# A change to a kernel

A Trainium2 kernel in raw Bass. Each change is traced through the code before it is run; then its result is given, and at the end why.

## The inputs

From the reference program:

~~~python
kernel_name = 'mk_decoder_postln_d1_seqx_r4_3ec612'
~~~

The reference program's inputs, by name, type and shape:

~~~text
x: float32 [8, 256, 256]
ctx_1024: float32 [8, 256, 256]
L0_attn_w_qkv: float32 [256, 768]
L0_attn_b_qkv: float32 [768]
L0_attn_w_proj: float32 [256, 256]
L0_attn_b_proj: float32 [256]
L0_xattn_Wq: float32 [256, 256]
L0_xattn_Wk: float32 [256, 256]
L0_xattn_Wv: float32 [256, 256]
L0_xattn_gru_wih: float32 [768, 256]
L0_xattn_gru_whh: float32 [768, 256]
L0_xattn_gru_bih: float32 [768]
L0_xattn_gru_bhh: float32 [768]
L0_xattn_slot_norm_w: float32 [256]
L0_xattn_input_norm_w: float32 [256]
L0_ffn_expert_sel: float32 [16, 256]
L0_ffn_keys: float32 [16, 256, 64]
L0_ffn_values: float32 [16, 64, 256]
L0_ffn_route_scale: float32 [1]
~~~

## The kernel

This version passes the check below. Parts that the changes do not touch are left out, as marked.

~~~python
from contextlib import ExitStack
import concourse.bass as bass
from concourse import mybir
F32, F32R, BF16 = mybir.dt.float32, mybir.dt.float32r, mybir.dt.bfloat16
ALU = mybir.AluOpType
ACT = mybir.ActivationFunctionType
AX = mybir.AxisListType
B, T, D = 8, 256, 256
P = 128
H, DH = 16, 16
NT = T // P
NC = D // P
G3 = 3 * D
NE, EH, TOPK = 16, 64, 4
NH = NE * EH // P
ITERS = 3
PAIRS = B // 2
# ... lines 18 to 28 left out
EXPERT_LINKS = 2 * 11
EXPERT_LINKS_BEFORE = 9
def due(per, i, k, back=0, step=1):
    return (i * per + (1 - back) * per + k) * step
# ... lines 33 to 37 left out
def decoder_layer(nc, x, xT, ctx, w_qkv, w_proj, wq, wk, wv, wihT, whhT, eselT, keys, values, cols, lines, out):
    stack = ExitStack()
    with stack:
        def sb(name, shape, dt=F32, where=stack):
            return where.enter_context(nc.sbuf_tensor(name, shape, dt))
# ... lines 43 to 168 left out
        std2 = sb("std2", [P, 2, NT], where=s2)
# ... lines 170 to 213 left out
        uu_ok, uT_mm = event("uu_ok", 2), event("uT_mm", 2)
        var2, rstd2, x2_ok = event("var2", 2), event("rstd2", 2), event("x2_ok", 2)
        xf_ok = event("xf_ok", 2)
        tT_mm, tT_hi, tT_lo = event("tT_mm", 2), event("tT_hi", 2), event("tT_lo", 2)
        lg_mm, lg_ok, lT_mm, lx_ok = event("lg_mm", 2), event("lg_ok", 2), event("lT_mm", 2), event("lx_ok", 2)
# ... lines 219 to 225 left out
        links = [0]
        def next_link():
            links[0] += 1
            return links[0]
# ... lines 230 to 237 left out
        def beside(quad, third):
            period, place = divmod(quad, 8)
            work = []
            for name, per, first in BESIDE.get((place, third), ()):
                low, high = BOUNDS[name]
                if low <= per * period + first < high:
                    work.append((name, per * period + first))
# ... lines 245 to 248 left out
            for third in range(3):
                for name, n in beside(quad, third):
                    for part in range(2 if name == "yT" else 1):
                        b = 6 + turn % 2
                        BESIDE_BANK[name, n, part], BESIDE_FREE[name, n, part] = b, freed[b]
                        freed[b] = {"neg": (neg_ok, n + 1), "k": (k_lo, n + 1), "q": (q_lo, n + 1), "v": (v_ok, n + 1),
                                    "yT": (yn_ok, 2 * n + part + 1), "y": (y_lo, n + 1), "pr": (u1_ok, n + 1),
                                    "x1T": (x1T_ok, n + 1)}[name]
                        turn += 1
        def context(j):
            cT, kT, *vg = ((0, 1, 3, 2, 0), (1, 3, 2, 4, 5))[j]
            jobs = [(("cT", j), cT, cT_lo, 2, 2 + j + 1), (("kT", j), kT, kT_lo, 2, 2 + j + 1)]
            return jobs + [(("vg", 3 * j + g), vg[g], vg_lo, 6, 6 + 3 * j + g + 1) for g in range(3)]
        def front(u):
            return [(("ss", u), 0, ms_ok, UNITS, u + 1), (("sc", u), 3, sc_ok, UNITS, u + 1), (("rb", u), 1, rb_ok, UNITS, u + 1)]
        def mid(u):
            return [(("r", u), 4, r_ok, UNITS, u + 1), (("z", u), 5, zt_ok, UNITS, u + 1), (("hn", u), 6, g_ok, UNITS, u + 1),
                    (("tt", u), 2, tt_ok, UNITS, u + 1)]
        def back(u):
            return [(("xn", u), 7, np_ok, UNITS, u + 1)]
        jobs2 = mid(0)
        for u in range(UNITS):
            jobs2 += (front(u + 1) if u + 1 < UNITS else []) + back(u)
            jobs2 += context(0)[:1] if u == 4 else []
            jobs2 += mid(u + 1) if u + 1 < UNITS else []
            jobs2 += context(0)[1:] + context(1)[:1] if u == 4 else []
        jobs2 += context(1)[1:2] + [(("uT", 0), 0, x2_ok, 2, 1)] + context(1)[2:]
        jobs2 += [(("uT", 1), 6, x2_ok, 2, 2)] + front(UNITS)
        BANK2 = {job[0]: job[1] for job in jobs2}
        FIRST_BANK = {("cT", 0): (0, max_ok, 3 * QUADS), ("kT", 0): (1, max_ok, 3 * QUADS),
                      ("vg", 0): (0, cT_lo, due(2, -1, 3)), ("vg", 1): (1, kT_lo, due(2, -1, 3)),
                      ("vg", 2): (0, vg_lo, due(6, -1, 7)), ("cT", 1): (1, vg_lo, due(6, -1, 8)),
                      ("kT", 1): (0, vg_lo, due(6, -1, 9)), ("vg", 3): (1, cT_lo, due(2, -1, 4)),
                      ("vg", 4): (0, kT_lo, due(2, -1, 4)), ("vg", 5): (1, vg_lo, due(6, -1, 10)),
                      ("ss", UNITS): (2, exp_ok, 3 * QUADS), ("sc", UNITS): (3, exp_ok, 3 * QUADS),
# ... lines 284 to 294 stand in the diff
        for name, n in EXPERT_ORDER:
            b, signal, per = {"tT": (n, tT_lo, 2), "lg": (n, lg_ok, 2), "lT": (n, lx_ok, 2), "gT": (n, gT_lo, 2),
                              "h": (4 + n % 2, h_relu, 8), "gb": (6 + n % 2, h_ok, 8), "half": (2 + n, u3_ok, 2), "o": (2 + n, u3_ok, 2)}[name]
            jobs3.append(((name, n), b, signal, per, n + 1 + (per if (name, n) in AHEAD else 0)))
        def bank_free(jobs, i, key, final=False):
            at = [job[0] for job in jobs].index(key)
            b = jobs[at][1]
            before = [job for job in jobs[:at] if job[1] == b and not (final and job[4] > job[3])]
            last = [job for job in jobs if job[1] == b][-1]
            _, _, signal, per, k = before[-1] if before else last
            return b, signal, due(per, i, k, back=0 if before else 1)
        def split3(pe, dst, left, right, first, last):
            for n, (a, b) in enumerate(PASSES):
                mm = pe.matmul(dst, left(a), right(b), start=first and n == 0, stop=last and n == 2,
                               skip_group_check=True)
            return mm
        def transpose4(pe, b, src):
            for c in range(2):
                for t in range(2):
                    mm = pe.transpose(halves(b)[:, c, t * P:(t + 1) * P], src(t, c), ident[:, :])
            return mm
        VG_ROWS = (((0, 2, 0),), ((0, 1, 0), (1, 1, 1)), ((0, 2, 1),))
        def f32(ap):
            return ap.bitcast(F32)
        block = stack.enter_context(nc.Block())
        @block.sync
        def _(sp):
            def rows(w, n):
                return w.rearrange("(c p) n -> p c n", p=P)
            def load_x(n):
                after(sp, u1_ok, n - 1)
                sp.dma_start(x_in[:, n % 2, :, :], x[n, :, :].rearrange("(t p) d -> p t d", p=P)).then_inc(x_arr[n % 2], 16)
            def load_xT(pair):
                after(sp, xT_lo, 2 * pair)
                sp.dma_start(xT_in[:, :, :], rows(xT[pair, :, :], NC)).then_inc(xT_arr, 16)
# ... lines 330 to 345 left out
            def operands(n, half):
                sp.wait_ge(rows_out[n % 2], 16 * 6 * (n // 2 + 1))
                after(sp, t_mm, 3 * (4 * (n - 2) + 2 * half + 2))
                pairs = slice(4 * half, 4 * half + 4)
                for e in range(2):
                    sp.dma_start(f32(q_op[48 * e:48 * e + 48, n % 2, e, pairs, :]).rearrange("p q t -> p (q t)"),
                                 q_rows[n, :, :, :].rearrange("(s e) r w -> e r s w", e=2)[e, :, 2 * half:2 * half + 2, :]
                                 ).then_inc(ops_in[n % 2][half], 16)
                sp.dma_start(f32(k_op[0:K_ROWS, n % 2, pairs, :]).rearrange("p q t -> p (q t)"),
                             k_rows[n, :, :, :].rearrange("(s e) r w -> (e r) s w", e=2)[:, 2 * half:2 * half + 2, :]
                             ).then_inc(ops_in[n % 2][half], 16)
            def maxima(hh):
                n, half = hh // 2, hh % 2
                sp.wait_ge(neg_ok, hh + 1)
                for e in range(2):
                    sp.dma_start(f32(q_op[K_ROWS:K_ROWS + 1, n % 2, e, 4 * half:4 * half + 4, :]),
# ... lines 362 to 385 left out
            for quad in QUADS_AND_TAIL:
# ... lines 387 to 393 left out
                if place == 0:
                    if 1 <= 2 * period + 1 < B:
                        operands(2 * period + 1, 1)
                    if 1 <= period + 1 < PAIRS:
# ... lines 398 to 401 left out
                elif place == 1 and 1 <= period + 1 < PAIRS:
# ... lines 403 to 411 left out
                elif place == 6:
# ... lines 413 to 415 left out
                    if 2 <= period + 3 < PAIRS:
# ... lines 417 to 429 left out
            with sp.Fori(1, PAIRS) as i:
                load_context(i)
            with sp.Fori(0, PAIRS) as i:
# ... lines 433 to 436 left out
            for j in range(2):
                sp.wait_ge(stored[j], 16 * (PAIRS + 1))
        @block.gpsimd
        def _(pool):
# ... lines 441 to 464 left out
            def rstd(i, var, ev, std, k, slot):
                pool.wait_ge(var, due(2, i, k))
                pool.tensor_tensor(std[:, 1, :], std[:, 0, :], half_neg[:, :], ALU.pow).then_inc(ev, 1)
# ... lines 468 to 508 left out
            for quad in QUADS_AND_TAIL:
                period, place = divmod(quad, 8)
                if place == 5 and 1 <= period + 2 < PAIRS:
# ... lines 512 to 518 left out
                if place == 5 and 1 <= period + 2 < PAIRS:
# ... lines 520 to 538 left out
            pool.tensor_copy(spread[:, :, :], spread32[:, :, :]).then_inc(consts, 1)
            def cross(i, last=False):
                def attn_lo(u):
                    j = u % 2
                    pool.wait_ge(at_hi, due(UNITS, i, u + 1))
                    pool.tensor_tensor(attn_hl[:, j, LO, :, :], attn[:, j, :, :],
                                                    f32(attn_hl[:, j, HI, :, :]), ALU.subtract).then_inc(at_lo, 1)
                for u in range(UNITS):
                    if u + 1 < UNITS:
                        slot_norm(i, u + 1)
                    attn_lo(u)
                    if u < UNITS - 2:
                        j = u % 2
                        pool.wait_ge(sl_hi, due(6, i, 2 + u + 1))
                        pool.tensor_tensor(slots_hl[:, j, LO, :, :], slots[:, j, :, :],
                                                        f32(slots_hl[:, j, HI, :, :]), ALU.subtract).then_inc(sl_lo, 1)
                    if u == 3 and not last:
                        context_scale(i)
                    if last and u < 4:
                        part, staged = ((keys_hl, st_keys), (values_hl, st_values))[u // 2]
                        half = slice(u % 2 * (NC if u < 2 else NH) // 2, (u % 2 + 1) * (NC if u < 2 else NH) // 2)
                        pool.wait_ge(ffn_hi, u + 1)
                        pool.tensor_tensor(part[:, LO, half, :], staged[:, half, :], f32(part[:, HI, half, :]), ALU.subtract).then_inc(ffn_lo, 1)
                if not last:
                    next_slots_lo(i, 0)
                    rstd(i, var2, rstd2, std2, 1, 0)
                    next_slots_lo(i, 1)
                    slot_norm(i, UNITS)
                    rstd(i, var2, rstd2, std2, 2, 1)
            with pool.Fori(0, PAIRS - 1) as i:
                cross(i)
            cross(PAIRS - 1, last=True)
            def experts(i, first=False):
                for j in range(2):
                    for g in range(4):
                        n = 4 * j + g
                        pool.wait_ge(h_hi, due(8, i, n + 1))
                        pool.tensor_tensor(hid_hl[:, j, LO, 2 * g:2 * g + 2, :], hid[:, g, :, :],
                                           f32(hid_hl[:, j, HI, 2 * g:2 * g + 2, :]), ALU.subtract).then_inc(h_lo, 1)
                        if first and n < 2:
                            rstd(PAIRS - 1, var2, rstd2, std2, n + 1, n)
                for j in range(2):
                    rstd(i, var3, rstd3, std3, j + 1, j)
            experts(0, True)
            with pool.Fori(1, PAIRS) as i:
                experts(i)
        @block.scalar
        def _(act):
            def copy(dst, src, **kw):
                return act.activation(dst, src, ACT.Copy, **kw)
            act.wait_ge(consts, 1)
            copy(warm[:, :], mean_col[:, :])
            def text_hi(piece):
                pair, c = divmod(piece, 2)
                act.wait_ge(xT_arr, 16 * (pair + 1))
                after(act, v_mm, 2 * pair)
                copy(xT_hl[:, HI, c, :], xT_in[:, c, :]).then_inc(xT_hi, 1)
            def operand_hi(n, mm, hl, bias, hi, b):
                pair, c = divmod(n, 2)
                act.wait_ge(mm, n + 1)
                for batch in range(2):
                    after(act, rows_out[batch], 16 * 6 * pair)
                act.activation(hl[:, HI, :, c, :], halves(b), ACT.Identity, bias=bias).then_inc(hi, 1)
            def queries_hi(n, b):
                operand_hi(n, q_mm, q_hl, bq_col[:, n % 2:n % 2 + 1], q_hi, b)
            def keys_hi(n, b):
                operand_hi(n, k_mm, k_hl, bq_col[:, NC + n % 2:NC + n % 2 + 1], k_hi, b)
            def maxima_out(hh):
                act.wait_ge(neg_mm, hh + 1)
                after(act, neg_in[hh % 2], 32 * (hh // 2))
                copy(negT[:, hh % 2, :], bank[BESIDE_BANK["neg", hh, 0]][0:8, 0:T]).then_inc(neg_ok, 1)
            def exps(quad, third):
                act.wait_ge(t_mm, 3 * quad + third + 1)
                after(act, pv_mm, quad - 2)
                dst = pT1[:, quad % 3, :, :] if third == 2 else pT0[:, quad % 3, 2 * third:2 * third + 2, :]
                act.activation(dst, bank[2 + (3 * quad + third) % 2][:, :].rearrange("p (h n) -> p h n", h=4 if third == 2 else 2),
                               ACT.Exp).then_inc(exp_ok, 1)
            def heads_out(n, half):
                act.wait_ge(pv_mm, 4 * n + 2 * half + 2)
                after(act, yT_mm, 2 * n)
                copy(a_sb[:, half, :], bank[4 + half][:, :]).then_inc(a_ok, 1)
# ... lines 620 to 631 left out
            def context_text_hi(r, j, first=False):
                act.wait_ge(cT_mm, due(2, r, 2 + j + 1))
                act.wait_ge(vg_mm, due(6, r, 6 + 3 * j))
                copy(cT_hl[:, HI, :, :], halves(context_bank(("cT", j), first))).then_inc(cT_hi, 1)
            def context_keys_hi(r, j, first=False):
                act.wait_ge(kT_mm, due(2, r, 2 + j + 1))
                src = halves(context_bank(("kT", j), first))
# ... lines 639 to 641 left out
            def context_values_hi(r, j, g, first=False):
                act.wait_ge(c_rstd, due(2, r, 2 + j + 1))
                act.wait_ge(vg_mm, due(6, r, 6 + 3 * j + g + 1))
                src = halves(context_bank(("vg", 3 * j + g), first))
# ... lines 646 to 655 left out
            def first_context(quad):
                if quad == QUADS - 7:
                    for batch in range(2):
                        act.wait_ge(rows_out[batch], 16 * 6 * PAIRS)
# ... lines 660 to 704 left out
            for c in range(NC):
                for half, blocks in enumerate((slice(0, 4 * P), slice(4 * P, G3))):
                    act.wait_ge(prep_mm, 2 + 2 * c + half)
                    act.activation(v_w_hl[:, HI, c, blocks], bank[4 + 2 * c + half][:, 0:blocks.stop - blocks.start],
                                   ACT.Identity, scale=input_col[:, c:c + 1]).then_inc(prep_act, 1)
            for quad in QUADS_AND_TAIL:
# ... lines 711 to 715 left out
                for third in range(3):
# ... lines 717 to 731 left out
                    elif key == (4, 2) and 1 <= period + 2 < PAIRS:
# ... lines 733 to 735 left out
                    elif key == (5, 1) and 1 <= period + 2 < PAIRS:
# ... lines 737 to 757 left out
            def cross(i, last=False):
# ... lines 759 to 803 left out
                for u in range(UNITS):
                    if u + 1 < UNITS:
                        scale(u + 1)
                    reset_gate(u)
                    if u + 1 < UNITS:
                        soft(u + 1)
                    gates(u)
                    if u + 2 < UNITS:
                        start(u + 2)
                    slots_hi(u)
                    if u == 3 and not last:
                        context_squares(i, 0)
                        context_squares(i, 1)
                    if last and u < 4:
                        part, staged = ((keys_hl, st_keys), (values_hl, st_values))[u // 2]
                        half = slice(u % 2 * (NC if u < 2 else NH) // 2, (u % 2 + 1) * (NC if u < 2 else NH) // 2)
                        act.wait_ge(ffn_in, 32)
                        act.wait_ge(consts, 26)
                        copy(part[:, HI, half, :], staged[:, half, :]).then_inc(ffn_hi, 1)
                    if u == 4 and not last:
                        context_text_hi(i, 0)
                    if u + 1 < UNITS:
                        attn_hi(u + 1)
                    if u == 4 and not last:
                        context_hi(i, 0)
                        context_text_hi(i, 1)
                    if u == 4 and last:
                        act.wait_ge(ffn_lo, 4)
                        expert_text_hi(0, 0, FIRST_TEXT[0])
                        expert_text_hi(0, 1, FIRST_TEXT[1])
                if not last:
                    next_slots_hi(0)
                    start(UNITS)
                    context_hi(i, 1)
                    next_slots_hi(1)
# ... lines 839 to 846 stand in the diff
                act.wait_ge(lT_mm, due(2, i, j + 1))
                if j:
                    act.wait_ge(gt_ok, due(2, i, 1))
                else:
                    act.wait_ge(gt_ok, due(2, i, 2, back=1))
                act.activation(prb[:, :, 0:NE], bank[b][:, 0:NT * NE].rearrange("p (t e) -> p t e", t=NT),
                               ACT.Exp, scale=-1.0).then_inc(lx_ok, 1)
            def gates_hi(i, j, b):
                act.wait_ge(gT_mm, due(2, i, j + 1))
                act.wait_ge(gb_mm, due(8, i, 4 * j + 4, back=1))
                copy(gateT_hl[0:NE, j, :], bank[b][0:NE, 0:T]).then_inc(gT_hi, 1)
            def relu(i, n):
                act.wait_ge(h_mm, due(8, i, n + 1))
                if n >= 4:
                    act.wait_ge(h_lo, due(8, i, n - 3))
# ... lines 862 to 890 stand in the diff
                if not last:
# ... lines 892 to 897 stand in the diff
            exp_logits(0, 0, FIRST_TEXT[0])
# ... lines 899 to 905 stand in the diff
        def _(dve):
            def sub_hi(dst, src, hi):
                return dve.tensor_tensor(dst, src, f32(hi), ALU.subtract)
            prep = [0]
            def step(ins):
                ins.then_inc(prep_dve, 1)
                prep[0] += 1
                dve.wait_ge(prep_dve, prep[0])
            def text_lo(piece):
                dve.wait_ge(xT_hi, piece + 1)
                sub_hi(xT_hl[:, LO, piece % 2, :], xT_in[:, piece % 2, :], xT_hl[:, HI, piece % 2, :]).then_inc(xT_lo, 1)
            def operand_lo(n, hl, bias, hi, lo, b):
                dve.wait_ge(hi, n + 1)
                dve.scalar_tensor_tensor(hl[:, LO, :, n % 2, :], halves(b), bias, f32(hl[:, HI, :, n % 2, :]),
                                         ALU.add, ALU.subtract).then_inc(lo, 1)
            def queries_lo(n, b):
                operand_lo(n, q_hl, bq_col[:, n % 2:n % 2 + 1], q_hi, q_lo, b)
            def keys_lo(n, b):
                operand_lo(n, k_hl, bq_col[:, NC + n % 2:NC + n % 2 + 1], k_hi, k_lo, b)
            def values_out(n, b):
                dve.wait_ge(v_mm, n + 1)
                after(dve, pv_mm, 4 * (n - 2))
                for t in range(NT):
                    r = dve.tensor_tensor(v_aug[:, n % 3, t, :, 0:DH], halves(b)[:, t, :].rearrange("p (h d) -> p h d", d=DH),
                                          bv_row[:, :].rearrange("p (h d) -> p h d", d=DH), ALU.add)
                r.then_inc(v_ok, 1)
            def maxima(quad, third):
                hh, s2 = quad // 2, quad % 2
                fill = 3 * quad + third
                dve.wait_ge(n_mm, fill + 1)
                after(dve, neg_mm, hh - 1)
                if third == 0:
                    dst = neg_max[:, hh % 2, 0, :].rearrange("p (e s c) -> p s c e", s=2, c=2)[:, s2, :, :]
                    src = bank[fill % 2][:, :].rearrange("p (c e n) -> p c e n", c=2, e=2)
                else:
# ... lines 941 to 985 left out
            def context_text_lo(r, j, first=False):
                dve.wait_ge(cT_hi, due(2, r, 2 + j + 1))
                sub_hi(cT_hl[:, LO, :, :], halves(context_bank(("cT", j), first)), cT_hl[:, HI, :, :]).then_inc(cT_lo, 1)
            def context_keys_lo(r, j, first=False):
                dve.wait_ge(kT_hi, due(2, r, 2 + j + 1))
                src = halves(context_bank(("kT", j), first))
# ... lines 992 to 995 left out
            def context_values_lo(r, j, g, first=False):
                dve.wait_ge(vg_hi, due(6, r, 6 + 3 * j + g + 1))
                src = halves(context_bank(("vg", 3 * j + g), first))
# ... lines 999 to 1065 left out
            for c in range(NC):
                for half, blocks in enumerate((slice(0, 4 * P), slice(4 * P, G3))):
                    dve.wait_ge(prep_act, 9 + 2 * c + half)
                    step(dve.scalar_tensor_tensor(v_w_hl[:, LO, c, blocks], bank[4 + 2 * c + half][:, 0:blocks.stop - blocks.start],
# ... lines 1070 to 1128 left out
            def layer_norm(i, chain, per, src, stats, mv, std, var, rstd, k, result, ok):
                moments(i, chain, per, src, stats, mv, std, var)
                normal(i, src, mv, std, rstd, k, result, ok)
            def normal(i, src, mv, std, rstd, k, result, ok):
                dve.wait_ge(rstd, due(2, i, k))
# ... lines 1134 to 1142 left out
            def route(i, r, j):
                def linked():
                    dve.wait_ge(expert_chain, i * EXPERT_LINKS + next_link())
                dve.wait_ge(lx_ok, due(2, r, j + 1))
                dve.tensor_scalar(prb[:, :, 0:NE], prb[:, :, 0:NE], 1.0, None, ALU.add).then_inc(expert_chain, 1)
                linked()
                dve.reciprocal(prb[:, :, 0:NE], prb[:, :, 0:NE]).then_inc(expert_chain, 1)
                linked()
                dve.sem_inc(passed, 1)
                for t in range(NT):
                    ins = dve.max(top8[:, t, :], prb[:, t, 0:NE])
                ins.then_inc(expert_chain, 1)
                linked()
                dve.memset(top8[:, :, TOPK:], -1.0).then_inc(expert_chain, 1)
                linked()
                dve.sem_inc(passed, 1)
                for t in range(NT):
                    ins = dve.match_replace(prbx[:, t, :], top8[:, t, :], prb[:, t, :], 0.0)
                ins.then_inc(expert_chain, 1)
                linked()
                dve.wait_ge(gT_mm, due(2, r, 1) if j else due(2, r, 2, back=1))
                dve.tensor_tensor(gate[:, :, :], prb[:, :, 0:NE], prbx[:, :, 0:NE], ALU.subtract).then_inc(expert_chain, 1)
                linked()
                dve.tensor_reduce(gsum[:, :], gate[:, :, :], AX.X, ALU.add).then_inc(expert_chain, 1)
                linked()
                dve.tensor_scalar(gsum[:, :], gsum[:, :], 1e-9, None, ALU.max).then_inc(expert_chain, 1)
                linked()
                dve.reciprocal(ginv[:, :], gsum[:, :]).then_inc(expert_chain, 1)
                linked()
                for t in range(NT):
                    ins = dve.tensor_scalar(gate[:, t, :], gate[:, t, :], ginv[:, t:t + 1], route_col[:, 0:1], ALU.mult, ALU.mult)
                ins.then_inc(gt_ok, 1)
            def gates_lo(i, j, b):
                dve.wait_ge(gT_hi, due(2, i, j + 1))
                sub_hi(gateT_hl[32:32 + NE, j, :], bank[b][0:NE, 0:T], gateT_hl[0:NE, j, :]).then_inc(gT_lo, 1)
            def cross(i, last=False):
                links[0] = 0
                def next_slots(j):
                    dve.wait_ge(uT_mm, due(2, i, j + 1))
# ... lines 1182 to 1248 left out
                def norm(j):
                    dve.wait_ge(uT_mm, due(2, i, j + 1))
                    layer_norm(i, cross_chain, CROSS_LINKS, lambda t: halves(BANK2["uT", j])[:, t, :], stats2, mv2, std2, var2, rstd2, j + 1,
                               lambda t: x2[:, bass.ds(i * (2 * NT) + j * NT + t, 1), :], x2_ok)
# ... lines 1253 to 1265 left out
                    if u == 4 and last:
                        expert_text_lo(0, 0, FIRST_TEXT[0])
                        expert_text_lo(0, 1, FIRST_TEXT[1])
                    if u == 3 and not last:
                        context_mean(i)
                    if u == 4:
                        residual(0)
                        if not last:
                            context_lo(i, 0)
                            context_text_lo(i, 1)
                residual(1)
                if last:
                    assert links[0] == CROSS_LINKS - 4
                    links[0] = 0
                    route(0, 0, 0)
                    assert links[0] == EXPERT_LINKS_BEFORE
                    gates_lo(0, 0, FIRST_TEXT[0])
                if not last:
                    next_slots(0)
                    norm(0)
                if not last:
                    context_lo(i, 1)
                    next_slots(1)
                    dve.wait_ge(c_rstd, due(2, i, 2 + 2))
                    dve.tensor_copy(c_now[:, :, :], c_rs[:, :, :]).then_inc(c_kept, 1)
                    mean_square(UNITS)
                    norm(1)
                    assert links[0] == CROSS_LINKS
            with dve.Fori(0, PAIRS - 1) as i:
                cross(i)
            cross(PAIRS - 1, last=True)
            def last_norm(j):
                counted, links[0] = links[0], CROSS_LINKS - 4 + 2 * j
                dve.wait_ge(uT_mm, due(2, PAIRS - 1, j + 1))
                layer_norm(PAIRS - 1, cross_chain, CROSS_LINKS, lambda t: halves(LAST_TEXT[j])[:, t, :], stats2, mv2, std2, var2, rstd2,
# ... lines 1301 to 1336 stand in the diff
                    dve.wait_ge(u3_ok, due(2, i, j + 1))
# ... lines 1338 to 1344 stand in the diff
            experts(PAIRS - 1, True)
        @block.tensor
        def _(pe):
            def project(b, n, pair, which):
                for c in range(NC):
                    mm = split3(pe, bank[b][:, :], lambda a: wqkv_hl[:, a, which, c, n * P:(n + 1) * P],
                                lambda a: xT_hl[:, a, c, :], c == 0, c == 1)
                return mm
            def values_of(b, n):
                j = n % 2
                for t in range(NT):
                    at = j * T + t * P
                    for c in range(NC):
                        mm = split3(pe, halves(b)[:, t, :], lambda a: xT_hl[:, a, c, at:at + P],
                                    lambda a: wqkv_hl[:, a, 2, c, :], c == 0, c == 1)
                mm.then_inc(v_mm, 1)
            def natural(quad, third):
                n, fill = quad // 4, 3 * quad + third
                b = fill % 2
                if third == 0 and quad % 2 == 0:
                    pe.wait_ge(ops_in[n % 2][quad // 2 % 2], 16 * 3 * (n // 2 + 1))
                after(pe, max_ok, fill - 1)
                if third == 0:
                    for c in range(2):
                        for e in range(2):
                            pe.matmul(bank[b][:, (2 * c + e) * P:(2 * c + e + 1) * P], q_op[0:K_ROWS, n % 2, e, pair_of(quad, c), 0:P],
                                      k_op[0:K_ROWS, n % 2, pair_of(quad, c), 0:P], start=c + e == 0, stop=False, skip_group_check=True)
                    mm = pe.matmul(bank[b][:, :].rearrange("p (h n) -> p h n", h=4), ident16[:, :], mask16[:, :, :],
                                   start=False, stop=True, skip_group_check=True)
                else:
                    c = third - 1
                    for e in range(2):
                        pe.matmul(halves(b)[:, e, :], q_op[0:K_ROWS, n % 2, e, pair_of(quad, c), P:],
                                  k_op[0:K_ROWS, n % 2, pair_of(quad, c), :], start=e == 0, stop=False, skip_group_check=True)
                    mm = pe.matmul(halves(b)[:, :, P:], ident16[:, :], mask16[:, 0:2, :], start=False, stop=True, skip_group_check=True)
# ... lines 1380 to 1450 left out
            def free_bank(r, key, first):
                b, read, count = FIRST_BANK[key] if first else bank_free(jobs2, r, key)
                pe.wait_ge(read, count)
                return b
            def context_text(r, j, first=False):
                b = free_bank(r, ("cT", j), first)
                pe.wait_ge(c_arr[j], due(1, r, 2, step=16))
                transpose4(pe, b, lambda t, c: c_in[:, j, t, c * P:(c + 1) * P]).then_inc(cT_mm, 1)
            def context_keys(r, j, first=False):
                pe.wait_ge(cT_lo, due(2, r, 2 + j + 1))
                b = free_bank(r, ("kT", j), first)
# ... lines 1462 to 1466 left out
            def context_values_of(r, j, g, first=False):
                b = free_bank(r, ("vg", 3 * j + g), first)
                for half in range(2):
                    t, blk = divmod(2 * g + half, 3)
                    for c in range(NC):
                        mm = split3(pe, halves(b)[:, half, :], lambda a: cT_hl[:, a, c, t * P:(t + 1) * P],
# ... lines 1473 to 1477 left out
            def mean_squares(i, u, first=False):
                b = free_bank(i, ("ss", u), first)
# ... lines 1480 to 1484 left out
            def scores(i, u, first=False):
                j = u % 2
                b = free_bank(i, ("sc", u), first)
# ... lines 1488 to 1497 left out
            def scales(i, u, first=False):
                j = u % 2
                b = free_bank(i, ("rb", u), first)
# ... lines 1501 to 1543 left out
            for c in range(NC):
                for half, (lo, size) in enumerate(((0, 512), (512, 256))):
                    pe.wait_ge((q_lo, k_lo)[c], half + 1)
                    for o in range(NC):
                        mm = pe.matmul(bank[4 + 2 * c + half][:, 0:size], st_wv[:, o, c * P:(c + 1) * P], st_ihT[:, o, lo:lo + size],
# ... lines 1549 to 1572 left out
            def turned_logits(i, j, b):
                pe.wait_ge(lg_ok, due(2, i, j + 1))
                pe.sem_inc(passed, 1)
                for t in range(NT):
                    mm = pe.transpose(bank[b][:, t * NE:(t + 1) * NE], logT[:, j, t * P:(t + 1) * P], ident[0:NE, 0:NE])
                mm.then_inc(lT_mm, 1)
            def turned_gates(i, j, b):
                pe.wait_ge(gt_ok, due(2, i, j + 1))
                for t in range(NT):
                    mm = pe.transpose(bank[b][0:NE, t * P:(t + 1) * P], gate[:, t, :], ident[:, :])
                mm.then_inc(gT_mm, 1)
            def keys_of(n, b):
                j, g = n // 4, n % 4
                for half in range(2):
                    m = 2 * g + half
                    for c in range(NC):
                        mm = split3(pe, halves(b)[:, half, :], lambda a: keys_hl[:, a, c, m * P:(m + 1) * P],
                                    lambda a: x2T_hl[:, j, a, c, :], c == 0, c == 1)
                mm.then_inc(h_mm, 1)
            def cross(i, last=False):
# ... lines 1593 to 1633 left out
                def text(j):
                    b, read, count = bank_free(jobs2, i, ("uT", j), last)
                    if last and j:
                        b, read, count = LAST_TEXT[1], tt_ok, due(UNITS, i, UNITS)
                    pe.wait_ge(read, count)
                    pe.wait_ge(uu_ok, due(2, i, j + 1))
                    transpose4(pe, b, lambda c, t: slots[:, j, c, t * P:(t + 1) * P]).then_inc(uT_mm, 1)
# ... lines 1641 to 1655 left out
                        for j in range(2):
                            transpose4(pe, FIRST_TEXT[j], lambda t, c: x2[:, j * NT + t, c * P:(c + 1) * P]).then_inc(tT_mm, 1)
                    if u == 4 and not last:
                        context_keys(i, 0)
                        context_values(i, 0)
                        context_text(i, 1)
                if not last:
                    context_keys(i, 1)
                text(0)
                if not last:
                    context_values(i, 1)
                if last:
                    pe.wait_ge(ffn_lo, 4)
                    text_logits(0, 0, FIRST_TEXT[0])
                    text_logits(0, 1, FIRST_TEXT[1])
                    pe.wait_ge(r_ok, due(UNITS, i, UNITS))
                    keys_of(0, 4)
                    turned_logits(0, 0, FIRST_TEXT[0])
                    pe.wait_ge(zt_ok, due(UNITS, i, UNITS))
                    keys_of(1, 5)
                    text(1)
                    for n in (2, 3):
                        pe.wait_ge(h_relu, due(8, 0, n - 1))
                        keys_of(n, 4 + n % 2)
                    pe.wait_ge(lx_ok, due(2, 0, 1))
                    turned_gates(0, 0, FIRST_TEXT[0])
                else:
                    text(1)
                if not last:
                    start(UNITS)
            with pe.Fori(0, PAIRS - 1) as i:
                cross(i)
            cross(PAIRS - 1, last=True)
            def text(j):
                transpose4(pe, j, lambda t, c: x2f[:, j, t, c * P:(c + 1) * P]).then_inc(tT_mm, 1)
# ... lines 1691 to 1698 stand in the diff
                    if name != "o":
                        pe.wait_ge(read, count)
                    j = n // 4 if name in ("h", "gb") else n
                    g = n % 4
                    r = i + 1 if ahead else i
                    if name == "tT":
                        pe.wait_ge(xf_ok, due(2, i, j + 1))
                        text(j)
                    elif name == "lg":
                        text_logits(r, j, b)
                    elif name == "lT":
                        turned_logits(r, j, b)
                    elif name == "gT":
                        turned_gates(r, j, b)
                    elif name == "h":
                        keys_of(n, b)
                    elif name == "gb":
                        pe.wait_ge(gT_lo, due(2, i, j + 1))
                        for half in range(2):
                            mm = pe.matmul(halves(b)[:, half, :], spread[:, 2 * g + half, :], gateT_hl[:, j, :], start=True, stop=True)
                        mm.then_inc(gb_mm, 1)
                    else:
                        t = 1 if name == "o" else 0
                        pe.wait_ge(h_lo, due(8, i, 4 * j + 4))
                        for m in range(NH):
                            mm = split3(pe, halves(b)[:, t, :], lambda a: hid_hl[:, j, a, m, t * P:(t + 1) * P],
                                        lambda a: values_hl[:, a, m, :], m == 0, m == NH - 1)
                        if name == "o":
                            mm.then_inc(o_mm, 1)
            experts(0, False, True)
            with pe.Fori(1, PAIRS - 1) as i:
                experts(i, False)
            experts(PAIRS - 1, True)
def laid_out(inputs):
    import numpy as _np
# ... lines 1734 to 1743 left out
    return {
        'x': of('x'), 'xT': of('x').reshape(PAIRS, 2 * T, D).transpose(0, 2, 1), 'ctx': of('ctx_1024'), 'w_qkv': _np.stack([w_qkv[0], w_qkv[1], w_qkv[2][:, order]]),
# ... lines 1746 to 1766 left out
~~~

## The check

Each version is built for the chip and then run in the instruction-level simulator with its race detector on. The run must end, and the outputs must be finite and agree with the reference within bounds. A version can fail by a data race, a semaphore race, a deadlock, NaN or inf, wrong values, a read of memory that it has not written, or a refusal by the build. The simulator fills memory that was never written with NaN and refuses most reads of bytes that still belong to an earlier tile.

## Change 1, to the kernel above

~~~diff
--- before.py
+++ after.py
@@ -284,11 +284,11 @@
                       ("rb", UNITS): (1, vg_lo, due(6, -1, 12))}
         def context_bank(key, first):
             return FIRST_BANK[key][0] if first else BANK2[key]
-        EXPERT_ORDER = [("gb", 0), ("gb", 1), ("lT", 1), ("h", 4), ("gb", 2), ("h", 5), ("gb", 3), ("h", 6), ("gT", 1), ("tT", 0),
-                        ("gb", 4), ("h", 7), ("gb", 5), ("lg", 0), ("gb", 6), ("gb", 7), ("tT", 1),
-                        ("half", 0), ("lT", 0), ("o", 0), ("lg", 1), ("half", 1), ("gT", 0), ("o", 1),
+        EXPERT_ORDER = [("gb", 0), ("gb", 1), ("gT", 1), ("h", 4), ("gb", 2), ("h", 5), ("gb", 3), ("h", 6),
+                        ("gb", 4), ("h", 7), ("tT", 0), ("gb", 5), ("gb", 6), ("gb", 7), ("lg", 0), ("tT", 1),
+                        ("half", 0), ("lT", 0), ("o", 0), ("lg", 1), ("half", 1), ("gT", 0), ("o", 1), ("lT", 1),
                         ("h", 0), ("h", 1), ("h", 2), ("h", 3)]
-        AHEAD = (("tT", 0), ("tT", 1), ("lg", 0), ("lT", 0), ("lg", 1), ("gT", 0), ("h", 0), ("h", 1), ("h", 2), ("h", 3))
+        AHEAD = (("tT", 0), ("tT", 1), ("lg", 0), ("lT", 0), ("lg", 1), ("gT", 0), ("lT", 1), ("h", 0), ("h", 1), ("h", 2), ("h", 3))
         FIRST_TEXT = (1, 3)
         LAST_TEXT = (0, 2)
         jobs3 = []
@@ -839,8 +839,11 @@
             with act.Fori(0, PAIRS - 1) as i:
                 cross(i)
             cross(PAIRS - 1, last=True)
-            def text(i, j):
-                act.wait_ge(x2_ok, due(2, PAIRS - 1, 2))
+            def text(i, j, first=False):
+                if first:
+                    act.wait_ge(uT_mm, due(2, PAIRS - 1, 2))
+                else:
+                    act.wait_ge(x2_ok, due(2, PAIRS - 1, 2))
                 act.wait_ge(tT_mm, due(2, i, j + 1, back=1))
                 copy(x2f[:, j, :, :], x2[:, bass.ds(i * (2 * NT) + j * NT, NT), :]).then_inc(xf_ok, 1)
             def exp_logits(i, j, b):
@@ -862,29 +865,34 @@
                 else:
                     act.wait_ge(h_lo, due(8, i, 8 + n - 3, back=1))
                 act.activation(hid[:, n % 4, :, :], halves(4 + n % 2), ACT.Relu).then_inc(h_relu, 1)
-            def experts(i, last):
+            def experts(i, last, first=False):
                 def hidden_hi(n):
                     j, g = n // 4, n % 4
                     act.wait_ge(h_ok, due(8, i, n + 1))
                     act.wait_ge(o_mm, due(2, i, j + 1, back=1))
                     copy(hid_hl[:, j, HI, 2 * g:2 * g + 2, :], hid[:, g, :, :]).then_inc(h_hi, 1)
-                hidden_hi(0)
-                exp_logits(i, 1, 1)
+                if first:
+                    hidden_hi(0)
+                    exp_logits(0, 1, 1)
+                else:
+                    gates_hi(i, 1, 1)
+                    hidden_hi(0)
+                relu(i, 4)
                 hidden_hi(1)
-                relu(i, 4)
                 if not last:
-                    text(i + 1, 0)
+                    text(i + 1, 0, first)
+                relu(i, 5)
                 hidden_hi(2)
-                relu(i, 5)
                 if not last:
-                    text(i + 1, 1)
+                    text(i + 1, 1, first)
+                relu(i, 6)
+                if first:
+                    gates_hi(0, 1, 1)
                 hidden_hi(3)
-                relu(i, 6)
-                gates_hi(i, 1, 1)
+                relu(i, 7)
+                hidden_hi(4)
                 if not last:
                     expert_text_hi(i + 1, 0, 0)
-                hidden_hi(4)
-                relu(i, 7)
                 hidden_hi(5)
                 hidden_hi(6)
                 hidden_hi(7)
@@ -892,6 +900,7 @@
                     expert_text_hi(i + 1, 1, 1)
                     exp_logits(i + 1, 0, 0)
                     gates_hi(i + 1, 0, 0)
+                    exp_logits(i + 1, 1, 1)
                     for n in range(4):
                         relu(i + 1, n)
             relu(0, 0)
@@ -899,7 +908,8 @@
             for n in range(1, 4):
                 relu(0, n)
             gates_hi(0, 0, FIRST_TEXT[0])
-            with act.Fori(0, PAIRS - 1) as i:
+            experts(0, False, True)
+            with act.Fori(1, PAIRS - 1) as i:
                 experts(i, False)
             experts(PAIRS - 1, True)
         @block.vector
@@ -1301,36 +1311,39 @@
                            j + 1, lambda t: x2[:, 2 * NT * (PAIRS - 1) + j * NT + t, :], x2_ok)
                 links[0] = counted
             def experts(i, last, first=False):
-                links[0] = EXPERT_LINKS_BEFORE
+                links[0] = EXPERT_LINKS_BEFORE * (1 if first else 2)
                 def gated(n):
                     dve.wait_ge(h_relu, due(8, i, n + 1))
                     dve.wait_ge(gb_mm, due(8, i, n + 1))
                     dve.tensor_tensor(hid[:, n % 4, :, :], halves(6 + n % 2), hid[:, n % 4, :, :], ALU.mult).then_inc(h_ok, 1)
                 gated(0)
+                if not first:
+                    gates_lo(i, 1, 1)
                 gated(1)
+                if first:
+                    route(0, 0, 1)
                 gated(2)
                 if first:
-                    last_norm(0)
-                route(i, i, 1)
+                    gates_lo(0, 1, 1)
                 gated(3)
                 if first:
+                    last_norm(0)
+                gated(4)
+                if first:
                     last_norm(1)
-                gates_lo(i, 1, 1)
                 if not last:
                     expert_text_lo(i + 1, 0, 0)
-                for n in range(4, 6):
+                for n in range(5, 8):
                     gated(n)
                 if not last:
                     logits(i + 1, 0, 0)
-                gated(6)
-                gated(7)
-                if not last:
                     expert_text_lo(i + 1, 1, 1)
                     route(i, i + 1, 0)
                     logits(i + 1, 1, 1)
                 for j in range(2):
                     if j and not last:
                         gates_lo(i + 1, 0, 0)
+                        route(i, i + 1, 1)
                     dve.wait_ge(o_mm, due(2, i, j + 1))
                     dve.wait_ge(y_ok, due(2, i, 1 if j else 2, back=1 - j))
                     dve.tensor_tensor(u3[:, :, :], halves(2 + j), x2[:, bass.ds(i * (2 * NT) + j * NT, NT), :], ALU.add).then_inc(u3_ok, 1)
@@ -1338,7 +1351,7 @@
                     dve.wait_ge(stored[j], due(1, i, 1, back=1, step=16))
                     layer_norm(i, expert_chain, EXPERT_LINKS, lambda t: u3[:, t, :], stats3, mv3, std3, var3, rstd3, j + 1,
                                lambda t: y_out[:, j, t, :], y_ok)
-                assert last or links[0] == EXPERT_LINKS_BEFORE + EXPERT_LINKS
+                assert last or links[0] == 2 * EXPERT_LINKS_BEFORE + EXPERT_LINKS
             experts(0, False, True)
             with dve.Fori(1, PAIRS - 1) as i:
                 experts(i, False)
@@ -1691,8 +1704,13 @@
             def experts(i, last, first=False):
                 for name, n in EXPERT_ORDER:
                     ahead = (name, n) in AHEAD
-                    if ahead and last:
+                    if ahead and last or first and (name, n) == ("gT", 1):
                         continue
+                    if first and (name, n) == ("h", 4):
+                        turned_logits(0, 1, 1)
+                    if first and (name, n) == ("gb", 4):
+                        pe.wait_ge(lx_ok, due(2, 0, 2))
+                        turned_gates(0, 1, 1)
                     if first and (name, n) in (("tT", 0), ("half", 0)):
                         pe.wait_ge(x2_ok, due(2, PAIRS - 1, 1 if name == "tT" else 2))
                     b, read, count = bank_free(jobs3, i, (name, n), last)
~~~

### Trace

1. Hunks in order.
 - Shared tables: EXPERT_ORDER moves `("lT", 1)` to after `("o", 1)` and adds it to AHEAD, moves `("gT", 1)` to third, and moves tT 0 and lg 0 later. This touches banks 0 and 1 and semaphores lx_ok, gT_lo, lg_ok.
 - ACT `text`: with `first`, waits on uT_mm instead of x2_ok before reading x2 into x2f.
 - ACT `experts`: hidden_hi, relu, text, gates_hi and exp_logits are reordered, with separate paths for `first`. Touches hid, hid_hl, gateT_hl, prb.
 - ACT tail of `experts`: adds `exp_logits(i + 1, 1, 1)`; the first trip is peeled off the loop.
 - DVE `experts`: route(.,.,1) moves ahead to the next pair, gates_lo and last_norm change place, and the link counter starts at 9 or 18.
 - DVE assert: the link total changes.
 - PE `experts`: `gT 1` is skipped in the first trip; `turned_logits(0, 1, 1)` and `turned_gates(0, 1, 1)` are issued by hand.

2. Counting base. `due(per, i, k)` returns `(i + 1) * per + k`, so a signal of `per` starts its own count at per. For h_lo, pair 0's first increment gives 9. For var2, pair 3's first gives 3*2+2+1 = 9. For gT_hi, pair 0's second gives 4.

3. Do the link counts hold? `route` calls `linked()` nine times. The first trip starts at 9, runs route for pair 0 j=1 (18), then both routes of pair 1 (36), and two norms at two links each, 40. The assert wants 2*9 + 22 = 40. Trip 1 starts at 22 + 18 = 40, which continues the same running count. The numbers agree.

4. Bank 1 in steady state: order gT1, tT1, lg1, lT1. For gT1, `before` is empty, so the wait uses the last job, lT1, with k = 2 + 2 = 4 and back=1: lx_ok at 2i + 4. That equals due(2, i, 2), the read of this pair's turned logits. tT1 then waits for gT_lo of pair i at 2. Both orders close.

5. Bank 1 in the first trip: FIRST_TEXT[0] is 1, so turned_gates(0, 0) stood there. Does `turned_logits(0, 1, 1)` overwrite it too early? It stands before h 4, after gb 0, and gb 0 waited `pe.wait_ge(gT_lo, due(2, i, j + 1))`. gates_lo itself waited on gT_hi, so both readers are done. It closes.

6. prb, prbx and gate reuse: `exp_logits(i+1, 1)` waits gt_ok due(2, i+1, 1), which follows the last read of prb by route for j=0. route with j=1 waits `gT_mm` due(2, r, 1) before rewriting gate. For j=1 this is closed by those two waits.

7. The relaxed wait in `text(1, j, True)`. It reads x2 of pair 1, written in cross(1). PE's last `text(1)` comes after bank waits on x2_ok of earlier pairs (uT 0 and uT 1 sit in banks 0 and 6 with signal x2_ok), so uT_mm at its last value carries that ordering to ACT. The x2f reuse wait is tT_mm at 3 + j, already issued for pair 0 in cross. It closes.

8. The moved last_norm calls against the pool. Pool's first trip: `pool.wait_ge(h_hi, due(8, i, n + 1))`, the subtraction with `.then_inc(h_lo, 1)`, then `if first and n < 2: rstd(PAIRS - 1, var2, rstd2, std2, n + 1, n)`. At n=0 pool raises h_lo to 9 and then stands at `pool.wait_ge(var, due(2, i, k))`, var2 >= 9. The last cross trip does not call norm (`if not last: norm(0)`), so var2 is 8 and only `last_norm(0)` on DVE can supply the ninth. While pool stands there, h_lo stays at 9, because the n=1 subtraction comes behind on the same queue.

9. What does DVE run before last_norm(0)? Now: gated(0), gated(1), route(0,0,1), gated(2), gates_lo(0,1,1), gated(3), last_norm(0). gates_lo begins `dve.wait_ge(gT_hi, due(2, i, j + 1))`, gT_hi >= 4. The value stands at 3 after gates_hi(0, 0, FIRST_TEXT[0]). The next increment is ACT's gates_hi(0, 1, 1).

10. What does ACT run before gates_hi(0, 1, 1)? In the first trip: hidden_hi(0), exp_logits(0,1,1), relu(0,4), hidden_hi(1), text(1,0), relu(0,5), hidden_hi(2), text(1,1), relu(0,6), and only then `if first: gates_hi(0, 1, 1)`. relu(0,4) waits h_lo due(8,0,1) = 9, which is met. relu(0,5) waits `act.wait_ge(h_lo, due(8, i, n - 3))` = due(8,0,2) = 10.

11. Can h_lo reach 10 by another route? Its increments in the expert phase come from the one pool line, and pool has issued n=0 only. Pool's n=1 needs var2 >= 9, DVE's last_norm(0) needs gates_lo passed, gates_lo needs gT_hi >= 4, and ACT's gates_hi needs relu(0,5) passed, which needs h_lo >= 10. The ring is closed: pool → DVE → ACT → pool.

12. Does the former order have this ring? There last_norm(0) stood after gated(2), before gates_lo(0,1,1); gated(2) needs only relu 2 and gb 2, issued before any h_lo wait above its base of 8. Pool then passed rstd and produced h_lo 10. The change placed gates_lo in front of last_norm(0) while ACT kept gates_hi behind relu(6).

13. PE does not help: h 4 and h 5 can be issued, turned_gates(0,1,1) can raise gT_mm at gb 4 at best, and nothing there increments h_lo, var2 or gT_hi.

14. Weighing: the banks, prb reuse, x2f reads and link totals hold. The ring of step 11 depends on program order of four queues and exact counts, not on timing, so every schedule stops in the first expert trip. No certain earlier fault shows. The forecast is a hang, with ACT at h_lo >= 10, pool at var2 >= 9 and DVE at gT_hi >= 4.

Verdict before the run: it deadlocks (chance of passing: 3 in 100).

### Result

The version deadlocked.

~~~text
DeadlockException: Deadlock detected!
simulate(): machine quiescent with 46 timeline(s) still parked — deadlock:
  core 0 I-1829: parked on SemWait { wait: SyncWait { sync_type: semaphore, id: 232, ant_name: Some("h_lo"), wait_mode: sem_ge_imm, wait_value: Some(10), wait_reg: None }, receive_overhead_ns: 8 }
  core 0 I-3417: parked on SemWait { wait: SyncWait { sync_type: semaphore, id: 225, ant_name: Some("gT_hi"), wait_mode: sem_ge_imm, wait_value: Some(4), wait_reg: None }, receive_overhead_ns: 7 }
  core 0 I-395: parked on SemWait { wait: SyncWait { sync_type: semaphore, id: 237, ant_name: Some("y_ok"), wait_mode: sem_ge_reg, wait_value: None, wait_reg: Some("SP_tmp_392") }, receive_overhead_ns: 0 }
  core 0 I-7220: parked on SemWait { wait: SyncWait { sync_type: semaphore, id: 226, ant_name: Some("gT_lo"), wait_mode: sem_ge_imm, wait_value: Some(4), wait_reg: None }, receive_overhead_ns: 29 }
[cut]
~~~

## Trying a fix

Step 11's ring is confirmed. `h_lo` 10 is ACT's `relu(0, 5)`, `gT_hi` 4 is DVE's `gates_lo(0, 1, 1)`, and `gT_lo` 4 is PE's `gb 4`, which has already issued `turned_gates(0, 1, 1)`. Pool's `var2` wait is not in the printed part; the message is cut.

~~~diff
--- before.py
+++ after.py
@@ -882,4 +882,6 @@
                 if not last:
                     text(i + 1, 0, first)
+                if first:
+                    gates_hi(0, 1, 1)
                 relu(i, 5)
                 hidden_hi(2)
@@ -887,6 +889,4 @@
                     text(i + 1, 1, first)
                 relu(i, 6)
-                if first:
-                    gates_hi(0, 1, 1)
                 hidden_hi(3)
                 relu(i, 7)
~~~

With `gates_hi(0, 1, 1)` ahead of `relu(0, 5)`, it needs only `gT_mm` 4. PE reaches that after `h 6`, which needs `relu(0, 4)`, and after `route(0, 0, 1)`. DVE then runs both `last_norm` calls and pool raises `h_lo` to 10 and 11. `relu(0, 6)` is covered too. No count changes. The remaining risk is a race or wait in later trips that the hang concealed, chiefly the relaxed `uT_mm` wait in `text`. Chance of passing: 77 in 100.

The patched version passed the check.

The run confirms that moving `gates_hi(0, 1, 1)` cures the ring; the patched version was not run on a chip. It gives up `relu(0, 5)` ahead of that copy. Putting both `last_norm` calls before `gates_lo(0, 1, 1)` should open the ring as well, but that was not run. The forecast's "needs only `gT_mm` 4" omits `gb_mm` 8, already met. The relaxed `uT_mm` wait stands under `if first:`, so it is no risk of "later trips".

## Why change 1 failed

The rule comes from the code: in-order queues whose waits form a cycle stop under every schedule. Before the change, both `last_norm` calls stood ahead of `gates_lo`, so pool could go on and `relu(0, 6)` could pass before `gates_hi(0, 1, 1)` was due. The Trainium skill's "Debugging Trainium Hangs" lists unsatisfiable waits as a hang cause, so a chip would likely hang too; not run.

The trace in hindsight. Steps 8 to 11 decided it, and they hold. Step 14 miscounts: the ring of step 11 runs over three queues, ACT, DVE and pool, and not four, since step 13 leaves PE outside it. Step 12 is right that the former order had `last_norm(0)` before `gates_lo(i, 1, 1)`. Step 3 took two links per norm, and step 7 took the bank waits on `x2_ok`, with part of their lines left out. The patched version passed with the link counter and the relaxed `uT_mm` wait unchanged, so the simulator found no fault in either; the chip is not settled by that. The trace named no second fault.

To carry over. When work is reordered on one in-order queue, list the counts that each queue blocks on, and check that the producer of such a count does not now stand behind a wait that needs, directly or through other queues, a later increment of the blocked queue. A helper queue that mixes two duties, as pool does here with `h_lo` and `rstd`, is easy to miss.
